# A change to a kernel

A Trainium2 kernel in Tile for eight cores. Each change is traced through the code before it is run; then its result is given, and at the end why.

## The inputs

From the reference program:

~~~python
kernel_name = 'mk_sandwich_d1_jaxref_r8_ac9704'
~~~

The reference program's inputs, by name, type and shape, before any split over the cores:

~~~text
L0_attn_x: bfloat16 [16, 512, 128]
L0_attn_Wq: bfloat16 [128, 512]
L0_attn_Wk: bfloat16 [128, 512]
L0_attn_Wv: bfloat16 [128, 512]
L0_attn_Wo: bfloat16 [512, 128]
L0_ffn_w1_w: bfloat16 [512, 128]
L0_ffn_w1_s: bfloat16 [512]
L0_ffn_w2_w: bfloat16 [512, 128]
L0_ffn_w2_s: bfloat16 [512]
L0_ffn_h1_w: bfloat16 [512, 512]
L0_ffn_h1_s: bfloat16 [512]
L0_ffn_h2_w: bfloat16 [512, 512]
L0_ffn_h2_s: bfloat16 [512]
L0_ffn_w3_w: bfloat16 [128, 512]
L0_ffn_w3_s: bfloat16 [128]
~~~

## The kernel

This version passes the check below.

~~~python
import numpy as np
import ml_dtypes
import concourse.bass as bass
import concourse.tile as tile
from concourse import mybir
BF = mybir.dt.bfloat16
F = mybir.dt.float32
AF = mybir.ActivationFunctionType
OP = mybir.AluOpType
GAMMA = 0.99
EPS = 1e-5
ACT_P = (
    (("As", 0), ("Ms", 0), ("A2", 0)),
    (("As", 0), ("Ms", 0), ("A2", 0), ("Ms", 1)),
)
NB = 2
T = 512
def input_shard_spec():
    return {"L0_attn_x": (("core_a", "core_b", "hbm"), None, None)}
def _tables():
    p = np.arange(128)
    j = np.arange(4)
    eps2 = EPS * GAMMA ** (-2.0 * (2 * p[:, None] + 256 * (j // 2)[None, :] + (j % 2)[None, :]))
    ginv = GAMMA ** (-1.0 * (p[:, None] + 128 * j[None, :]))
    gt = np.broadcast_to(GAMMA ** np.arange(T)[None, :], (128, T))
    return np.ascontiguousarray(np.concatenate([eps2, ginv, gt], axis=1).astype(np.float32))
def kernel(tc, ins, outs):
    nc = tc.nc
    out = outs[0]
    x = ins["L0_attn_x"]
    tab_d = nc.inline_tensor(_tables(), name="ktab")
    from contextlib import ExitStack
    with ExitStack() as es:
        cp = es.enter_context(tc.sbuf_pool(name="const", bufs=1))
        wp = es.enter_context(tc.sbuf_pool(name="work", bufs=2))
        pp = es.enter_context(tc.psum_pool(name="pp", bufs=2))
        def sc_pair():
            return pp.tile([128, 1024], F, name="sc")
        def gn_bank(dt=F):
            return pp.tile([128, 512 if dt == F else 1024], dt, name="gn" if dt == F else "gnb", tag="gn", bufs=4)
        xn = cp.tile([128, NB, 2, 2, 128], BF, name="xn")
        tab = cp.tile([128, 8 + T], F, name="tab")
        wqkv = cp.tile([128, 3, 512], BF, name="wqkv")
        Wo = cp.tile([128, 4, 128], BF, name="Wo")
        xv = x.rearrange("b (h p j) d -> p b h j d", h=2, j=2)
        nc.sync.dma_start(out=xn[:, 0], in_=xv[:, 0])
        nc.scalar.dma_start(out=wqkv[:, 0], in_=ins["L0_attn_Wq"][:, :])
        nc.sync.dma_start(out=wqkv[:, 1], in_=ins["L0_attn_Wk"][:, :])
        nc.sync.dma_start(out=wqkv[:, 2], in_=ins["L0_attn_Wv"][:, :])
        nc.sync.dma_start(out=tab[:], in_=tab_d[:])
        nc.sync.dma_start(out=xn[:, 1], in_=xv[:, 1])
        raw = {}
        for n, ko, ki in (("w1", 4, 1), ("w2", 4, 1), ("h1", 4, 4), ("h2", 4, 4), ("w3", 1, 4)):
            w = cp.tile([128, ko, ki * 128], BF, name="raw_" + n)
            nc.sync.dma_start(out=w[:], in_=ins[f"L0_ffn_{n}_w"].rearrange("(k p) i -> p k i", p=128))
            sv = cp.tile([128, ko], BF, name="s_" + n)
            nc.sync.dma_start(out=sv[:], in_=ins[f"L0_ffn_{n}_s"].rearrange("(k p) -> p k", p=128))
            raw[n] = (w, sv, ko, ki)
        nc.sync.dma_start(out=Wo[:], in_=ins["L0_attn_Wo"].rearrange("(g p) d -> p g d", p=128))
        eps2 = tab[:, 0:4]
        ginv = tab[:, 4:8]
        gt = tab[:, 8:8 + T]
        eps1 = cp.tile([128, 4], F, name="eps1")
        nc.vector.memset(eps1[:], EPS)
        mhalf = cp.tile([128, 4], F, name="mhalf")
        nc.vector.memset(mhalf[:], -0.5)
        warm = cp.tile([128, 4], F, name="warm")
        nc.gpsimd.tensor_tensor(warm[:], eps1[:], mhalf[:], op=OP.pow)
        zero = cp.tile([128, 512], BF, name="zero")
        nc.vector.memset(zero[:], 0.0)
        ident = cp.tile([128, 128], BF, name="ident")
        m_le = cp.tile([128, 128], BF, name="m_le")
        m_lt = cp.tile([128, 128], BF, name="m_lt")
        m_bd = cp.tile([128, 128], BF, name="m_bd")
        for m in (ident, m_le, m_lt, m_bd):
            nc.vector.memset(m[:], 1.0)
        tri = dict(pattern=[[1, 128]], fill=0.0, base=0, channel_multiplier=-1)
        bd3 = m_bd[:].rearrange("p (b r) -> p b r", r=32)
        def build_ident():
            nc.gpsimd.affine_select(ident[:], ident[:], compare_op=OP.is_equal, **tri)
            nc.gpsimd.affine_select(m_le[:], m_le[:], compare_op=OP.is_ge, **tri)
        def build_masks():
            nc.gpsimd.affine_select(m_lt[:], m_lt[:], compare_op=OP.is_gt, **tri)
            nc.gpsimd.affine_select(bd3, bd3, pattern=[[-32, 4], [0, 32]], compare_op=OP.is_ge, fill=0.0, base=0, channel_multiplier=1)
            nc.gpsimd.affine_select(bd3, bd3, pattern=[[32, 4], [0, 32]], compare_op=OP.is_ge, fill=0.0, base=31, channel_multiplier=-1)
        wT = {}
        def prep_scale(n, k0, k1):
            w, sv, ko, ki = raw[n]
            for k in range(k0, k1):
                if ki * ko > 4:
                    nc.vector.tensor_scalar(w[:, k], w[:, k], sv[:, k:k + 1], None, op0=OP.mult)
                else:
                    nc.gpsimd.tensor_tensor(w[:, k], w[:, k], sv[:, k:k + 1].broadcast_to([128, ki * 128]), op=OP.mult)
        def prep_tr(n, i0, per, eng):
            w, sv, ko, ki = raw[n]
            if n not in wT:
                wT[n] = cp.tile([128, ki, ko * 128], BF, name="T_" + n)
            ps = gn_bank(BF)
            for i in range(i0, i0 + per):
                for k in range(ko):
                    c = ((i - i0) * ko + k) * 128
                    nc.tensor.transpose(ps[:, c:c + 128], w[:, k, i * 128:(i + 1) * 128], ident[:])
            dst = wT[n][:, i0:i0 + per].rearrange("p a b -> p (a b)")
            if eng:
                nc.vector.tensor_copy(dst, ps[:, 0:512])
            else:
                nc.scalar.copy(dst, ps[:, 0:512])
        def all_prep():
            prep_scale("w1", 0, 4)
            prep_scale("w2", 0, 4)
            yield
            prep_tr("w1", 0, 1, 1)
            prep_scale("w3", 0, 1)
            yield
            prep_tr("w2", 0, 1, 0)
            prep_scale("h1", 0, 2)
            yield
            prep_tr("w3", 0, 4, 1)
            prep_scale("h1", 2, 4)
            yield
            for i in range(4):
                prep_tr("h1", i, 1, i % 2)
                prep_scale("h2", i, i + 1)
                yield
            for i in range(4):
                prep_tr("h2", i, 1, i % 2)
                yield
        def rstd_of(mv, eps_ap, name):
            r = wp.tile([128, 2], F, name=name)
            nc.gpsimd.tensor_tensor(r[:], mv[:, :, 1], eps_ap, op=OP.add)
            nc.gpsimd.tensor_tensor(r[:], r[:], mhalf[:, 0:2], op=OP.pow)
            return r
        def stats(src2, name):
            st = wp.tile([128, 2, 6], F, name=name + "_st")
            mv = wp.tile([128, 2, 2], F, name=name + "_mv")
            for j in range(2):
                nc.vector.bn_stats(st[:, j], src2[:, j])
            for j in range(2):
                nc.vector.bn_aggr(mv[:, j], st[:, j])
            return mv
        def normed(dst, src2, mv, r):
            for j in range(2):
                nc.vector.tensor_scalar(dst[:, j], src2[:, j], mv[:, j, 0:1], r[:, j:j + 1], op0=OP.subtract, op1=OP.mult)
        def norm_steps(src2, name, dst_view, gap):
            mv = stats(src2, name)
            r = rstd_of(mv, eps1[:, 0:2], name + "_r")
            for _ in range(gap):
                yield
            xh = wp.tile([128, 2, 128], BF, name=name + "_xh")
            normed(xh, src2, mv, r)
            ps = gn_bank(BF)
            for j in range(2):
                nc.tensor.transpose(ps[:, j * 128:(j + 1) * 128], xh[:, j], ident[:])
            if gap:
                yield
            nc.vector.tensor_copy(dst_view, ps[:, 0:256].rearrange("d (j p) -> d j p", j=2))
        class Unit:
            def __init__(self, idx, b, h, gp, xT, oT, prev):
                self.b, self.h, self.gp, self.oT, self.prev = b, h, gp, oT, prev
                self.xT = xT[:, 256 * h:256 * h + 256]
                self.acts = ACT_P[idx % len(ACT_P)]
                self.gc = [slice((2 * gp + gl) * 128, (2 * gp + gl + 1) * 128) for gl in range(2)]
            def pT(self):
                out = []
                for w in range(2):
                    ps = gn_bank()
                    for gl in range(2):
                        nc.tensor.matmul(ps[:, gl * 256:(gl + 1) * 256], wqkv[:, w, self.gc[gl]], self.xT, start=True, stop=True, skip_group_check=True)
                    t = wp.tile([128, 512], BF, name="qk"[w] + "T", bufs=3)
                    nc.scalar.copy(t[:], ps[:])
                    out.append(t)
                self.qT, self.kT = out
            def pN(self):
                gb = ginv[:, 2 * self.h:2 * self.h + 2].unsqueeze(2).broadcast_to([128, 2, 256])
                cols = slice(self.gp * 256, self.gp * 256 + 256)
                out = []
                for w in (1, 2, 0):
                    ps = gn_bank()
                    for i in range(2):
                        nc.tensor.matmul(ps[:, i * 256:(i + 1) * 256], self.xT[:, i * 128:(i + 1) * 128], wqkv[:, w, cols], start=True, stop=True, skip_group_check=True)
                    t = wp.tile([128, 2, 256], BF, name="qkv"[w] + "n", bufs=5)
                    pv = ps[:].rearrange("p (i d) -> p i d", i=2)
                    if w == 2:
                        nc.vector.tensor_tensor(t[:], pv, gb, op=OP.mult)
                    else:
                        nc.scalar.copy(t[:], pv)
                    if w == 1:
                        self.kw = wp.tile([128, 2, 256], BF, name="kw", bufs=5)
                        nc.gpsimd.tensor_tensor(self.kw[:], t[:], gb, op=OP.mult)
                    out.append(t)
                self.kn, self.vn, self.qn = out
            def state_mm(self, ps, src, names, i, first):
                for z, (lh, rh) in enumerate(names):
                    L, R = getattr(src, lh), getattr(src, rh)
                    for gl in range(2):
                        c = slice(gl * 128, (gl + 1) * 128)
                        o = (2 * z + gl) * 128
                        nc.tensor.matmul(ps[:, o:o + 128], L[:, i, c], R[:, i, c],
                                         start=(first and z == 0 and gl == 0), stop=True, skip_group_check=True)
            def state_evac(self, dst, ps, nz):
                nc.vector.tensor_tensor(dst, ps[:, 0:nz * 256].rearrange("p (z d) -> p z d", d=128),
                                        m_bd[:].unsqueeze(1).broadcast_to([128, 2 * nz, 128]), op=OP.mult)
            def state_a(self, names, tag):
                nz = len(names)
                ps = gn_bank()
                t = wp.tile([128, 2, 2 * nz, 128], BF, name=tag)
                if self.h == 1:
                    for i in range(2):
                        self.state_mm(ps, self.prev, names, i, i == 0)
                    self.state_evac(t[:, 0], ps, nz)
                return ps, t, names
            def state_b(self, part):
                ps, t, names = part
                self.state_mm(ps, self, names, 0, self.h == 0)
                self.state_evac(t[:, 1], ps, len(names))
                return t
            def scores(self, lT, rT, strict, nm, bufs):
                t = wp.tile([128, 4, 4, 128], BF, name=nm, bufs=bufs)
                for hp in range(2):
                    ps = sc_pair()
                    for s in range(4):
                        for h in (2 * hp, 2 * hp + 1):
                            c = (h % 2) * 512 + s * 128
                            nc.tensor.matmul(ps[:, c:c + 128],
                                             lT[32 * h:32 * h + 32, s * 128:(s + 1) * 128],
                                             rT[32 * h:32 * h + 32, s * 128:(s + 1) * 128],
                                             start=True, stop=True, skip_group_check=True)
                    bv = ps[:].rearrange("p (s t) -> p s t", t=128)
                    tv = t[:, 2 * hp:2 * hp + 2].rearrange("p h s t -> p (h s) t")
                    if (nm, hp) in self.acts:
                        nc.scalar.copy(tv, bv)
                        nc.gpsimd.affine_select(tv, tv, pattern=[[0, 8], [1, 128]],
                                                compare_op=OP.is_gt if strict else OP.is_ge,
                                                fill=0.0, base=0, channel_multiplier=-1)
                    else:
                        nc.vector.tensor_tensor(tv, bv, (m_lt if strict else m_le)[:].unsqueeze(1).broadcast_to([128, 8, 128]), op=OP.mult)
                return t
            def intra(self, bank, lh, mat):
                for s in range(4):
                    gl, il = s // 2, s % 2
                    for h in range(4):
                        c0 = gl * 128 + h * 32
                        nc.tensor.matmul(bank[32 * h:32 * h + 32, s * 128:(s + 1) * 128], lh[:, il, c0:c0 + 32], mat[:, h, s],
                                         start=False, stop=True, skip_group_check=True)
            def inter_slots(self):
                return [(gl, il, slice((2 * gl + il) * 128, (2 * gl + il + 1) * 128)) for il in ((1,) if self.h == 0 else (0, 1)) for gl in range(2)]
            def inter(self, bank, S, R, first):
                for n, (gl, il, c) in enumerate(self.inter_slots()):
                    nc.tensor.matmul(bank[:, c], S[:, il, gl], R[:, c], start=(first and n == 0), stop=True, skip_group_check=True)
            def sA(self):
                self.As = self.scores(self.kT, self.qT, False, "As", 3)
            def sM(self):
                self.Ms = self.scores(self.qT, self.kT, True, "Ms", 2)
            def sA2(self):
                self.A2 = self.scores(self.qT, self.wT, False, "A2", 2)
            def cs_a(self):
                self.pCS = self.state_a((("kn", "kw"), ("qn", "vn")), "CS")
            def cs_b(self):
                t = self.state_b(self.pCS)
                self.Ss, self.Cs = t[:, :, 0:2], t[:, :, 2:4]
            def g_a(self):
                self.pG = self.state_a((("kn", "Yn"),), "Gs")
            def g_b(self):
                self.Gs = self.state_b(self.pG)
            def w_inter(self):
                self.wb = gn_bank()
                self.inter(self.wb, self.Ss, self.qT, True)
            def w_intra(self):
                self.intra(self.wb, self.kw, self.As)
                self.wT = wp.tile([128, 512], BF, name="wT")
                nc.vector.tensor_tensor(self.wT[:].rearrange("p (g t) -> p g t", g=2), self.wb[:].rearrange("p (g t) -> p g t", g=2),
                                        gt[:, self.h * 256:self.h * 256 + 256].unsqueeze(1).broadcast_to([128, 2, 256]), op=OP.mult)
            def sY(self):
                yb = gn_bank()
                for n, (gl, il, c) in enumerate(self.inter_slots()):
                    nc.tensor.matmul(yb[:, (il * 2 + gl) * 128:(il * 2 + gl + 1) * 128], self.kT[:, c], self.Cs[:, il, gl],
                                     start=(n == 0), stop=True, skip_group_check=True)
                for s in range(4):
                    gl, il = s // 2, s % 2
                    for h in range(4):
                        c0 = gl * 128 + h * 32
                        nc.tensor.matmul(yb[:, il * 256 + c0:il * 256 + c0 + 32], self.Ms[:, h, s], self.vn[:, il, c0:c0 + 32],
                                         start=False, stop=True, skip_group_check=True)
                self.Yn = wp.tile([128, 2, 256], BF, name="Yn", bufs=5)
                nc.scalar.mul(self.Yn[:].rearrange("p i d -> p (i d)"), yb[:], -1.0)
            def o_inter(self):
                self.ob = gn_bank()
                self.inter(self.ob, self.Cs, self.wT, True)
                self.inter(self.ob, self.Gs, self.qT, False)
            def o_intra(self):
                self.intra(self.ob, self.Yn, self.As)
                self.intra(self.ob, self.vn, self.A2)
                nc.scalar.copy(self.oT[:, 2 * self.gp:2 * self.gp + 2].rearrange("p g t -> p (g t)"), self.ob[:])
        def post_steps(b, h, oT, send, gap):
            ps = gn_bank()
            for j in range(2):
                for g in range(4):
                    nc.tensor.matmul(ps[:, j * 128:(j + 1) * 128],
                                     oT[:, g].rearrange("p (t j) -> p j t", j=2)[:, j], Wo[:, g],
                                     start=(g == 0), stop=(g == 3))
            y2 = wp.tile([128, 2, 128], F, name="y2")
            nc.scalar.copy(y2[:].rearrange("p j d -> p (j d)"), ps[:, 0:256])
            yield
            mv = stats(y2, "ln2")
            r = rstd_of(mv, eps2[:, 2 * h:2 * h + 2], "ln2_r")
            for _ in range(gap):
                yield
            yl = wp.tile([128, 2, 128], BF, name="yl")
            normed(yl, y2, mv, r)
            x2 = wp.tile([128, 2, 128], F, name="x2", bufs=3)
            nc.vector.tensor_tensor(x2[:], yl[:], xn[:, b, h], op=OP.add)
            x2T = wp.tile([128, 256], BF, name="x2T")
            yield
            yield from norm_steps(x2, "ln3", x2T[:].rearrange("d (j p) -> d j p", j=2), gap)
            yield
            h0 = wp.tile([128, 4, 256], BF, name="h0")
            flat = lambda ap: ap.rearrange("p a t -> p (a t)")
            for k2 in range(2):
                p1, p2 = gn_bank(), gn_bank()
                for nm, p in (("w1", p1), ("w2", p2)):
                    for kk in range(2):
                        k = 2 * k2 + kk
                        nc.tensor.matmul(p[:, kk * 256:(kk + 1) * 256], wT[nm][:, 0, k * 128:(k + 1) * 128], x2T[:], start=True, stop=True, skip_group_check=True)
                g = wp.tile([128, 512], BF, name="silu")
                nc.scalar.activation(g[:], p1[:], AF.Silu)
                nc.vector.tensor_tensor(flat(h0[:, 2 * k2:2 * k2 + 2]), p2[:], g[:], op=OP.mult)
                yield
            cur = h0
            for n in ("h1", "h2"):
                nx = wp.tile([128, 4, 256], BF, name="act_" + n)
                for k2 in range(2):
                    p = gn_bank()
                    for kk in range(2):
                        k = 2 * k2 + kk
                        for i in range(4):
                            nc.tensor.matmul(p[:, kk * 256:(kk + 1) * 256], wT[n][:, i, k * 128:(k + 1) * 128], cur[:, i], start=(i == 0), stop=(i == 3), skip_group_check=True)
                    nc.scalar.activation(flat(nx[:, 2 * k2:2 * k2 + 2]), p[:], AF.Gelu)
                    yield
                cur = nx
            ps = gn_bank()
            for j in range(2):
                for i in range(4):
                    nc.tensor.matmul(ps[:, j * 128:(j + 1) * 128], cur[:, i, j * 128:(j + 1) * 128], wT["w3"][:, i],
                                     start=(i == 0), stop=(i == 3))
            y2 = wp.tile([128, 2, 128], F, name="y2")
            nc.scalar.copy(y2[:].rearrange("p j d -> p (j d)"), ps[:, 0:256])
            yield
            mv = stats(y2, "ln4")
            r = rstd_of(mv, eps1[:, 0:2], "ln4_r")
            for _ in range(gap):
                yield
            yl = wp.tile([128, 2, 128], BF, name="yl4")
            normed(yl, y2, mv, r)
            final = cp.tile([128, 2, 128], BF, name=f"final{b}{h}")
            nc.vector.tensor_tensor(final[:], yl[:], x2[:], op=OP.add)
            for _ in range(gap):
                yield
            send(2 * b + h, final)
        every = [cp.tile([128, 8, 256], BF, name=f"every{k}") for k in range(4)]
        ov = out.rearrange("(r b) (h p j) d -> p b h r (j d)", b=NB, h=2, j=2)
        def send(k, final):
            cc.remote_dma_broadcast_einops(every[k][:], final[:].rearrange("p j d -> p (j d)"), remote_sem=cc.sems[k], repeat="R p f -> S p R f")
        def store(k):
            cc.wait_inc(cc.sems[k], 16, acquire=[every[k][:]])
            for r in range(0, 8, 4):
                nc.sync.dma_start(out=ov[:, k // 2, k % 2, r:r + 4], in_=every[k][:, r:r + 4])
        xTs = [wp.tile([128, T], BF, name="xT") for _ in range(NB)]
        oTs = [wp.tile([128, 4, 256], BF, name="oT", bufs=4) for _ in range(4)]
        U = []
        for idx in range(8):
            b, h, gp = idx // 4, (idx // 2) % 2, idx % 2
            U.append(Unit(idx, b, h, gp, xTs[b], oTs[2 * b + h], U[idx - 2] if h else None))
        def ln1(b, h, gap):
            return norm_steps(xn[:, b, h], "ln1", xTs[b][:, 256 * h:256 * h + 256].rearrange("d (p j) -> d j p", j=2), gap)
        lanes = []
        def point(k=1):
            for _ in range(k):
                for ln in list(lanes):
                    if next(ln, "end") == "end":
                        lanes.remove(ln)
        def ln1_rest():
            for b, h in ((0, 1), (1, 0), (1, 1)):
                yield from ln1(b, h, 2)
                yield
        ET = mybir.EngineType
        with tc.collective(replica_groups=[list(range(8))], shared_outs=[e[:] for e in every], sems=4) as cc:
            with tc.manual_schedule(engines={ET.PE, ET.Activation, ET.DVE, ET.Pool}):
                build_ident()
                wm = gn_bank()
                for _ in range(12):
                    nc.tensor.matmul(wm[:], zero[:, 0:128], zero[:], start=True, stop=True)
                for _ in ln1(0, 0, 0):
                    pass
                build_masks()
                U[0].pT()
                U[0].pN()
                U[1].pT()
                U[0].sA()
                U[1].pN()
                U[0].sM()
                U[0].cs_a()
                U[0].cs_b()
                lanes.append(ln1_rest())
                point(2)
                for n in range(8):
                    if n == 0:
                        lanes.append(all_prep())
                    has1, has2 = n + 1 < 8, n + 2 < 8
                    if has1:
                        U[n + 1].sA()
                    U[n].w_inter()
                    if n > 0:
                        U[n - 1].o_inter()
                    U[n].w_intra()
                    point()
                    if n > 0:
                        U[n - 1].o_intra()
                    if n in (2, 4, 6):
                        lanes.append(post_steps((n - 2) // 4, (n // 2 - 1) % 2, oTs[n // 2 - 1], send, 2))
                    point()
                    if has1:
                        U[n + 1].sM()
                    U[n].sY()
                    if has1:
                        U[n + 1].cs_a()
                    point()
                    if has1:
                        U[n + 1].cs_b()
                    point()
                    U[n].g_a()
                    U[n].sA2()
                    if has2:
                        U[n + 2].pT()
                    U[n].g_b()
                    point()
                    if has2:
                        U[n + 2].pN()
                    point()
                U[7].o_inter()
                U[7].o_intra()
                lanes.append(post_steps(1, 1, oTs[3], send, 1))
                while lanes:
                    point()
                for k in range(4):
                    store(k)
~~~

## The check

Each version is built for the chip and then run in the instruction-level simulator with its race detector on. The run must end, and the outputs must be finite and agree with the reference within bounds. A version can fail by a data race, a semaphore race, a deadlock, NaN or inf, wrong values, a read of memory that it has not written, or a refusal by the build. The simulator fills memory that was never written with NaN and refuses most reads of bytes that still belong to an earlier tile. Tile gives a tile its slot at its first write; tiles of one tag take their slots in the order in which the code first writes them, while other ready work may be reordered; a deadlock over slots is found when the kernel is built. The race detector takes semaphore waits and drains, with what follows from them, as order. Queue order serves between TensorE's matmuls and transposes, except in the row-tile case below; on another engine it does not order a compute instruction's write after an earlier compute instruction's read, whatever the distance. It also counts as data races, when nothing orders them, two engines on one PSUM bank and 32-partition quadrant, reads included; two matmuls from different row tiles of one tiling mode into one bank and quadrant; and two Pool instructions in which different Q7 cores both read or both write the same 16 partitions, the cores being counted from each operand's start partition. A wait on an engine's compute instruction covers its earlier compute instructions. Most reads of SBUF or PSUM bytes last written under another tensor's name are refused, padding included.

## Change 1, to the kernel above

~~~diff
--- before.py
+++ after.py
@@ -10,7 +10,6 @@
 GAMMA = 0.99
 EPS = 1e-5
 ACT_P = (
-    (("As", 0), ("Ms", 0), ("A2", 0)),
     (("As", 0), ("Ms", 0), ("A2", 0), ("Ms", 1)),
 )
 NB = 2
@@ -87,10 +86,10 @@
         def prep_scale(n, k0, k1):
             w, sv, ko, ki = raw[n]
             for k in range(k0, k1):
-                if ki * ko > 4:
+                if n == "w2":
+                    nc.vector.tensor_scalar(w[:, k], w[:, k], sv[:, k:k + 1], 0.5, op0=OP.mult, op1=OP.mult)
+                else:
                     nc.vector.tensor_scalar(w[:, k], w[:, k], sv[:, k:k + 1], None, op0=OP.mult)
-                else:
-                    nc.gpsimd.tensor_tensor(w[:, k], w[:, k], sv[:, k:k + 1].broadcast_to([128, ki * 128]), op=OP.mult)
         def prep_tr(n, i0, per, eng):
             w, sv, ko, ki = raw[n]
             if n not in wT:
@@ -166,7 +165,7 @@
                     ps = gn_bank()
                     for gl in range(2):
                         nc.tensor.matmul(ps[:, gl * 256:(gl + 1) * 256], wqkv[:, w, self.gc[gl]], self.xT, start=True, stop=True, skip_group_check=True)
-                    t = wp.tile([128, 512], BF, name="qk"[w] + "T", bufs=3)
+                    t = wp.tile([128, 512], BF, name="qk"[w] + "T", bufs=4)
                     nc.scalar.copy(t[:], ps[:])
                     out.append(t)
                 self.qT, self.kT = out
@@ -292,6 +291,8 @@
                 self.intra(self.ob, self.vn, self.A2)
                 nc.scalar.copy(self.oT[:, 2 * self.gp:2 * self.gp + 2].rearrange("p g t -> p (g t)"), self.ob[:])
         def post_steps(b, h, oT, send, gap):
+            if gap > 1:
+                yield
             ps = gn_bank()
             for j in range(2):
                 for g in range(4):
@@ -321,9 +322,11 @@
                     for kk in range(2):
                         k = 2 * k2 + kk
                         nc.tensor.matmul(p[:, kk * 256:(kk + 1) * 256], wT[nm][:, 0, k * 128:(k + 1) * 128], x2T[:], start=True, stop=True, skip_group_check=True)
-                g = wp.tile([128, 512], BF, name="silu")
-                nc.scalar.activation(g[:], p1[:], AF.Silu)
-                nc.vector.tensor_tensor(flat(h0[:, 2 * k2:2 * k2 + 2]), p2[:], g[:], op=OP.mult)
+                g = wp.tile([128, 512], BF, name="gate")
+                nc.scalar.activation(g[:], p1[:], AF.Tanh, scale=0.5)
+                sg = wp.tile([128, 512], BF, name="silu")
+                nc.vector.scalar_tensor_tensor(sg[:], g[:], 1.0, p1[:], op0=OP.add, op1=OP.mult)
+                nc.vector.tensor_tensor(flat(h0[:, 2 * k2:2 * k2 + 2]), p2[:], sg[:], op=OP.mult)
                 yield
             cur = h0
             for n in ("h1", "h2"):
@@ -392,16 +395,19 @@
                 for _ in ln1(0, 0, 0):
                     pass
                 build_masks()
+                lanes.append(ln1_rest())
                 U[0].pT()
                 U[0].pN()
+                point()
                 U[1].pT()
                 U[0].sA()
+                point()
                 U[1].pN()
+                point()
                 U[0].sM()
+                point()
                 U[0].cs_a()
                 U[0].cs_b()
-                lanes.append(ln1_rest())
-                point(2)
                 for n in range(8):
                     if n == 0:
                         lanes.append(all_prep())
@@ -417,22 +423,22 @@
                         U[n - 1].o_intra()
                     if n in (2, 4, 6):
                         lanes.append(post_steps((n - 2) // 4, (n // 2 - 1) % 2, oTs[n // 2 - 1], send, 2))
+                    if has1:
+                        U[n + 1].cs_a()
+                    if has2:
+                        U[n + 2].pT()
                     point()
                     if has1:
                         U[n + 1].sM()
                     U[n].sY()
                     if has1:
-                        U[n + 1].cs_a()
-                    point()
-                    if has1:
                         U[n + 1].cs_b()
                     point()
                     U[n].g_a()
+                    point()
                     U[n].sA2()
-                    if has2:
-                        U[n + 2].pT()
+                    point()
                     U[n].g_b()
-                    point()
                     if has2:
                         U[n + 2].pN()
                     point()
~~~

### Trace

1. The diff, hunk by hunk.
   - `ACT_P` keeps one tuple, so every unit also evacuates ("Ms", 1) by ScalarE copy and a Pool select.
   - `prep_scale` moves w1, w2 and w3 from Pool to VectorE, and w2 takes an extra 0.5.
   - `qT`/`kT` go to `bufs=4`.
   - `post_steps` yields once first when gap > 1.
   - Silu becomes Tanh(0.5x), an add-multiply on p1, and a multiply with p2. New tag "gate".
   - `ln1_rest` starts earlier, with four `point()` calls among the prologue units.
   - In the loop `cs_a(n+1)` and `pT(n+2)` move before the second point, and two points surround `sA2`.

2. `ACT_P`. With one tuple `idx % 1` is 0. `scores` runs `nc.scalar.copy(tv, bv)` and then the in-place `affine_select` with start partition 0, so each Q7 core touches its own 16 partitions. Tile orders copy, select and the reads in `sY` on the tile. The `is_gt` comparison is the same strict mask as m_lt. The `sc` banks are read by ScalarE only, and the next writer waits for that release. Closed.

3. `prep_scale`. w1 and w2 are [128,4,128], w3 is [128,1,512]. Operands are SBUF bf16, start partition 0, with a bf16 [P,1] scalar. The Trainium skill says VectorE reads such a scalar at its own dtype and that an immediate is fp32, so 0.5 beside it raises no dtype conflict. Output equals input exactly, not a shifted overlap. Each w and sv comes from its own DMA. `ki`, `ko` remain defined.

4. Gate arithmetic. silu(x) = 0.5·x·(1 + tanh(x/2)). `sg` is (tanh(x/2)+1)·x, and w2 carries the missing 0.5, exact in bf16 barring subnormals. w2 is used nowhere else. A bf16 tanh near −1 has spacing 2^-8, so the error after halving is at most about |x|·2^-10 in silu. This is small beside activations of order one and is followed by further layers and a norm. The bound itself is not printed, but nothing suggests it is reached.

5. Gate operands. `scalar_tensor_tensor(sg[:], g[:], 1.0, p1[:], ...)` reads g from SBUF and p1 from PSUM, one PSUM input; the next tensor_tensor reads p2 from PSUM and sg from SBUF. Could ScalarE and VectorE collide on p1's bank? The VectorE instruction reads g, which the Tanh writes, so it waits for that Tanh. p1 is released only after the VectorE read. g and sg are each wholly written before use under separate tags.

6. Is xT written before each `pT`? One `ln1` block takes four advances: stats, gap, transposes, copy. The prologue has four points, so block (0,1) is complete before the loop, and `U[2].pT()` at n=0 reads finished columns. Block (1,0) uses n=0 points 1 to 4; its reader is U[4] at n=2. Block (1,1) uses n=0 points 5, 6 and n=1 points 1, 2; its reader is U[6] at n=4. All writes precede their reads.

7. Weight transposes. The new loop has six points: after `w_intra`, after `pT`, after `cs_b`, after `g_a`, after `sA2`, after `pN`. `all_prep` needs twelve advances and ends at n=1 point 6. The first post lane starts at n=2. The h1 transposes begin at advance 5, after h1 scales 0–4; the h2 transposes at advance 9, after h2 scales at 5–8. Order holds.

8. Can the four `gn` banks be exhausted in program order? `sc` takes two tiles of two banks, `gn` the other four. Tile allocates from free slots, so count live tiles, not a rotation.
   - Prologue: ln1's ps is held from point 3 to 4, across `sM`, which uses only `sc`.
   - n=0: ln1's ps is held from point 3 to 4; with pG and a prep bank this is at most 3. U1 has h=0, so its `cs_a` writes no bank.
   - n=1 point 1: ln1 ps, ob and a prep bank make 3. Then ob is released in `o_intra`, `cs_a(2)` writes pCS, and `pT(3)` takes one bank, copies, then another: ln1 ps, pCS and two pT banks are 4 at most. Point 2 first copies ln1 ps out.
   
   A full pool only stalls for a copy earlier in the code, so there is no cycle.

9. Post lane, middle trip. Advance 1 is the new yield at n=2 point 2; ln3's ps is written at advance 8 (n=3 point 3) and copied at advance 9 (point 4), with `g_a` between: 2 banks. Advance 10 (point 5) takes p1, p2 beside pG: 3. Advance 11 follows `g_b` and `pN`. Advance 12 is n=4 point 1 beside ob: 2. The next lane trails by 12, so both never hold ln3 banks together. Last trip: lane C is at 11 after n=7, D has no initial yield; D's held ps at its advance 5 meets C's advance 16, one bank: 2. No deadlock found.

10. Is pCS damaged while held across `pT`, lanes, `sM` and `sY`? A start matmul clears bits only in its own bank, and those others have other slots. For h=1 the start is in `cs_a`; for h=0 it is in `cs_b`. `cs_a(n+1)` reads prev = U[n−1], whose kn, kw, qn, vn exist.

11. Work tags. CS has 2 slots: `cs_a(n+1)` follows `o_inter(n-1)`, CS[n−1]'s last reader, leaving CS[n] and the new one. qT after `o_inter(n-1)` needs units n, n+1, n+2, three of four slots; kT, last read in `sY(n)`, also three. Tag y2: lane A's second tile at A16 meets B's first (B2 = A14), two slots suffice. x2 has at most two live of three. Growth is about 4 KiB per partition, against visible totals far below the limit.

12. Sends and stores. The yield shifts sends by one point only; `while lanes` drains every lane before `store(k)`, and order 0 to 3 is kept.

13. Weighing: no certain or possible fault was found. The riskiest new access is pCS held over `pT`, lanes and `sY`, closed by the bank count of at most four with evacuations earlier in the code. The residual risk is the tanh rounding against unprinted bounds. The forecast is a pass.

Verdict before the run: it passes the check (chance of passing: 90 in 100).

### Result

The version passed the check.

## Why change 1 passed

A near version read memory that it had not written, or went out of bounds:

~~~text
concourse.bass_interp.WorkerFailure: Worker process crashed during simulation: 1 (exit code 1), 2 (exit code 1), 3 (exit code 1), 4 (exit code 1), 5 (exit code 1), 6 (exit code 1), 7 (exit code 1), 8 (exit code 1)
Worker 1 raised RuntimeError: Attempt to read data for sbuf tensor xT_154 (id: 32) accessed memory that's uninitialized
(The other workers' errors are in this exception's `raised`, and on stderr.)
~~~

From that version to this one:

~~~diff
--- before.py
+++ after.py
@@ -396,14 +396,17 @@
                     pass
                 build_masks()
+                lanes.append(ln1_rest())
                 U[0].pT()
                 U[0].pN()
+                point()
                 U[1].pT()
                 U[0].sA()
+                point()
                 U[1].pN()
+                point()
                 U[0].sM()
+                point()
                 U[0].cs_a()
                 U[0].cs_b()
-                lanes.append(ln1_rest())
-                point(2)
                 for n in range(8):
                     if n == 0:
~~~

The easiest place to break is the read of `xT` in `U[2].pT()`. Unit 2 has b=0, h=1, so it reads columns 256 to 512 of `xTs[0]`. Those columns are written only by the final `nc.vector.tensor_copy(dst_view, ...)` of the first `ln1_rest` block. With gap 2, the first advance takes the statistics, the second only passes the gap, the third does the transposes and the fourth does the copy.

The change moves `U[n + 2].pT()` ahead of the second loop point, so at n=0 only one loop point precedes it. Here `lanes.append(ln1_rest())` stands before `U[0].pT()` and four prologue `point()` calls follow. The copy is therefore written on the fourth, after `U[0].sM()`, and the loop starts with the block complete.

The near version differs only in this prologue. It has `point(2)` before the loop, plus one point at n=0, which makes three advances. `U[2].pT()` is then written before the copy, so no earlier write exists for Tile to order it after. The message names `xT_154` as uninitialized; it does not name the reading instruction, but in that version every other read of `xT` stands after the copy that writes its columns, which leaves the matmuls of `U[2].pT()`. The deciding rule, that most reads of unwritten memory are refused, this one among them, comes from the stated check and the message.

In the kernel before the change, six points preceded that `pT`.

On a chip. No chip run of this version is shown, and a pass in the simulator leaves that open.

The trace in hindsight. The forecast was right. Step 6 decided it: it counted four advances per `ln1` block, found block (0,1) complete before the loop, and placed its reader `U[2].pT()` at n=0. That is the very order whose loss broke the near version, although step 13 named the held pCS bank as the riskiest access instead. Recounted, the twelve `all_prep` advances, the six loop points, the trailing of lanes by 12 and the four live `gn` tiles agree with the code. No step that the forecast rests on is false. Step 2's remark that the `sc` banks are read by ScalarE only holds for the pairs listed in `ACT_P`; the pairs ("As", 1) and ("A2", 1) still take the `nc.vector.tensor_tensor` branch, as before the change. Step 4 left the tolerance open because the bounds are not printed; the pass settles that for the test's inputs. The pass also settles the slot question of steps 8 and 9 for this build.

To carry over. When a consumer moves ahead of `point()` calls that drive a generator lane, count the lane's advances up to the step that writes the consumer's operand, and check that this count is reached before the first consumer in code order.
